# A change to a kernel

A Trainium2 kernel in Tile. Each change is traced through the code before it is run; then its result is given, and at the end why.

## The inputs

The reference program's inputs, by name, type and shape:

~~~text
L0_attn_x: float32 [8, 1024, 512]
L0_attn_norm_g: float32 [512]
L0_attn_norm_b: float32 [512]
L0_attn_Wq: float32 [512, 1024]
L0_attn_Wkv: float32 [512, 2048]
L0_attn_q_scale: float32 [64]
L0_attn_k_scale: float32 [64]
L0_attn_null_kv: float32 [16, 4, 64]
L0_attn_Wout: float32 [1024, 512]
L0_ffn_attn_mask: bool [2048, 2048]
L0_ffn_Wg: float32 [512, 16]
L0_ffn_Wq: float32 [16, 512, 64]
L0_ffn_bq: float32 [16, 64]
L0_ffn_Wkv: float32 [16, 512, 128]
L0_ffn_bkv: float32 [16, 128]
L0_ffn_Wo: float32 [16, 64, 512]
L0_ffn_bo: float32 [512]
L0_ffn_ln_g: float32 [512]
L0_ffn_ln_b: float32 [512]
~~~

## The kernel

This version passes the check below. Parts that the changes do not touch are left out, as marked.

~~~python
import collections
import math
import numpy as np
import concourse.bass as bass
import concourse.tile as tile
from concourse import mybir
from concourse._compat import with_exitstack
F32 = mybir.dt.float32
F16 = mybir.dt.float16
BF16 = mybir.dt.bfloat16
AF = mybir.ActivationFunctionType
ALU = mybir.AluOpType
AX = mybir.AxisListType
PSUM = bass.MemoryType.PSUM
DRAM = bass.MemoryType.DRAM
EPS = 1e-5
H = 16
DH = 64
N = 1024
D = 512
# ... lines 21 to 27 stand in the diff
SN = 32.0
# ... lines 29 to 35 stand in the diff
FLAG = 6.0
FPER = 2.0
LPREV = 1.0
NLAST = 5
LDUE = 13.0
LPER = 0.3
NLEAD = 4.0
RDUE = 6.0
NWAIT = 4
SMB = 4
# ... lines 46 to 58 stand in the diff
def _slopes():
    start = 2.0 ** (-2.0 ** (-(math.log2(H) - 3)))
    return np.array([start * start**i for i in range(H)], dtype=np.float32)
def shape_constants():
    tok = np.arange(N)
    kaug = np.zeros((64, N), np.float32)
    qaug = np.zeros((H, 17, N), np.float32)
    s = _slopes() * np.float32(256.0)
    hi = s.astype(np.float16).astype(np.float32)
    lo = s - hi
    for r in range(NQB):
        for half in range(2):
            row = 47 + 2 * r + half
            kaug[row] = (tok - 128 * r) / 16.0
            qaug[:, row - 47] = np.where(tok[None, :] // 128 == r, (lo if half else hi)[:, None], 0.0)
    kaug[63] = SK
    nbias = (hi + lo)[None, :, None] * ((np.array([-2, -1])[None] - 128 * np.arange(NQB)[:, None]) / 16.0)[:, None]
# ... lines 76 to 111 left out
class Event:
    def __init__(self):
        self.t, self.waiting = None, []
# ... lines 115 to 120 left out
        self.waiting = collections.deque()
    def give(self, tile, t):
        self.given[id(tile)] = t
        while self.taken and id(self.taken[0]) in self.given:
            self.free.append(self.given.pop(id(self.taken.popleft())))
        while self.waiting and self.free:
            task = self.waiting.popleft()
            self.m.resume(task, self.take(task))
    def take(self, task):
        task.floor = max(task.floor, self.free.popleft())
# ... lines 131 to 139 left out
    waiting = ()
    def __init__(self, banks, name, cap):
        self.banks, self.name, self.cap, self.held = banks, name, cap, 0
# ... lines 143 to 151 left out
        task.floor = max(task.floor, got[0])
# ... lines 153 to 156 left out
    def give(self, tile, t):
        self.held -= 1
        self.banks.idle.append((t, self.banks.index.pop(id(tile))))
class Task:
    def __init__(self, gen, due, now, last, seq):
        self.gen, self.due, self.now, self.last, self.seq = gen, due, now, last, seq
        self.floor = 0.0
    def at(self):
        return max(self.floor, self.now + LATENCY[self.last])
class Machine:
# ... lines 167 to 170 left out
        self.cur = None
    def spawn(self, gen, due=None):
        c = self.cur
        self.seq += 1
        self.alive += 1
        task = Task(gen, c.due if due is None else due, c.now if c else 0.0, c.last if c else None, self.seq)
        self.resume(task, None)
        self.cur = c
        return task
    def at(self):
        return self.cur.at()
    def set(self, ev, t=None):
        c = self.cur
        ev.t = c.at() if t is None else t
        for task in ev.waiting:
            task.floor = max(task.floor, ev.t)
            self.resume(task, None)
        self.cur = c
    def give(self, ring, tile):
        c = self.cur
        ring.give(tile, c.at())
        self.cur = c
    def resume(self, task, value):
        self.cur = task
        while True:
# ... lines 196 to 201 left out
            if isinstance(want, Event):
                if want.t is None:
                    want.waiting.append(task)
                    return
                task.floor = max(task.floor, want.t)
            elif isinstance(want, Ring):
                if want.waiting or not want.free:
                    want.waiting.append(task)
# ... lines 210 to 236 left out
    def run(self):
        while self.alive:
            best = None
            for e in ENGINES:
                f, pick = self.free[e], None
                for o in self.asked[e]:
                    start = max(f, o.want[2])
                    ring = o.want[3]
                    if ring:
                        if ring.waiting or not ring.free:
# ... lines 247 to 250 left out
                    key = (start, o.due, o.seq)
# ... lines 252 to 256 left out
            engine, cost, _, ring = task.want
            for o in engine.split("|"):
                self.asked[o].remove(task)
            if isinstance(cost, tuple) and e != "sp":
                cost = cost[engine.split("|").index(e)]
# ... lines 262 to 268 left out
            value = ring.take(task) if ring else e
            task.last, task.floor = e, 0.0
            self.resume(task, value)
@with_exitstack
def attention_block(ctx, tc, x, norm_g, norm_b, Wq, Wkv, q_scale, k_scale, null_kv, Wout, ln_g, ln_b,
                    kaug, nbias, qaug, pick, out):
    nc = InOrder(tc, ["tensor", "scalar", "vector", "gpsimd", "sync"])
    B = x.shape[0]
    NT, NS = B * NQB, B * H
    const = ctx.enter_context(tc.tile_pool(name="const", bufs=1))
    sb = ctx.enter_context(tc.tile_pool(name="sb", bufs=1))
    sm = ctx.enter_context(tc.tile_pool(name="sm", bufs=SMB))
    dr = ctx.enter_context(tc.tile_pool(name="dr", bufs=1, space=DRAM))
    ps = ctx.enter_context(tc.tile_pool(name="ps", bufs=2, space=PSUM))
    m = Machine()
    def fl(ap):
        return ap.rearrange("p a b -> p (a b)")
    def pe(n):
        return max(27.0, n / 2.4) + 3.0
    def act(n, psum=False):
        return n * 0.833 + (52.0 if psum else 93.0)
    def dve(n):
        return n / 0.96 + 69.0
    def pool(n):
        return n * 2.1 + 148.0
    def either(n):
        return dve(n), pool(n)
    def aside(n, T=NBANK, ns=None):
# ... lines 297 to 305 stand in the diff
    banks = Banks(lambda name, i: ps.tile([128, 512], F32, name=name, tag=f"bank{i}", bufs=1), 6)
# ... lines 307 to 316 stand in the diff
        "bs": ring("bs", [128, D], F32),
        "ph": ring("ph", [128, 512], F16), "pl": ring("pl", [128, 512], F16), "pf": ring("pf", [128, 512], F32),
        "qc": ring("qc", [128, N], F16, bufs=NBUF), "ka": ring("ka", [128, N], F16, bufs=NBUF),
        "sns": ring("sns", [128, NQB, H, 2], F32, bufs=3), "m0": ring("m0", [128, NQB, H], F32, bufs=3),
        "vs": ring("vs", [128, NQB, 65], F16),
        "vt": ring("vt", [128, NQB, 258], F16),
        "tT": ring("tT", [128, 128], F16, sm, bufs=4),
    }
    nc.scalar.preload_act_table_set("natural_log_exp_and_others")
    def rows(ap, width, name):
        t = const.tile([128, width], F32, name=name)
        nc.sync.dma_start(t, ap.unsqueeze(0).to_broadcast([128, width]))
        return t
    dmask = const.tile([128, 128], BF16, name="dmask")
# ... lines 331 to 351 stand in the diff
        kss = rows(k_scale, DH, "kss")
        t = m.at()
        yield "sp", copy(1 << 18), 0.0
# ... lines 355 to 370 stand in the diff
        nc.scalar.activation(y, v, AF.Ln)
        yield "act", act(width)
        nc.scalar.activation(y, y, AF.Exp, scale=-0.5)
        t = sm.tile([128, width], F32, name=tag + "t", tag=tag + "t")
        yield "pool", pool(width)
        nc.gpsimd.tensor_tensor(t, y, y, ALU.mult)
        yield "pool", pool(width)
        nc.gpsimd.tensor_tensor(t, t, v, ALU.mult)
        yield "pool", pool(width)
        nc.gpsimd.tensor_scalar(t, t, -0.5 * gain, 1.5 * gain, ALU.mult, ALU.add)
        yield "pool", pool(width)
        nc.gpsimd.tensor_tensor(y, y, t, ALU.mult)
        return y
    def on_engine(e):
        return nc.vector if e == "dve" else nc.gpsimd
    def weight(rows_, cols, name):
        return tuple(const.tile([128, rows_ // 128, cols], F16, name=name + x) for x in "hl")
    wk, wv, wq = weight(D, 1024, "wk"), weight(D, 1024, "wv"), weight(D, 1024, "wq")
    wo = weight(1024, D, "wo")
    split = {}
    WDUE = {"k0": -50.0, "v0": -48.0, "k1": -46.0, "v1": -44.0, "q0": -42.0, "q1": -40.0, "o": -10.0}
    def weights():
        turns = 0
# ... lines 394 to 400 stand in the diff
                turns += 1
                st = yield stage
                yield "sp", copy(1 << 18), 0.0
                nc.sync.dma_start(st, src[c * 128 : (c + 1) * 128, c0 : c0 + 512])
                m.spawn(split_chunk(key, w, c, o, st, stage, st))
    def weights_q():
        for c in range(4):
            stage = R[("ot", "of", "ot")[c % 3]]
            tile_ = yield stage
            st = tile_.rearrange("p a b -> p (a b)" if c % 3 != 1 else "p q s e d -> p (q s e d)").bitcast(F32)
            yield "sp", copy(1 << 19), QLOAD
            nc.sync.dma_start(st, Wq[c * 128 : (c + 1) * 128])
# ... lines 413 to 438 stand in the diff
        small = copy(1 << 13)
        nk = sb.tile([32, DH], F32, name="nk")
        for e in range(2):
            yield "sp", small, 0.0
            nc.sync.dma_start(nk[16 * e : 16 * e + 16],
                              null_kv.rearrange("(j e) (n s) d -> s e j n d", e=2, s=2)[0, e])
        nsq = sb.tile([32, DH], F32, name="nsq")
        yield "dve", dve(64)
        nc.vector.tensor_mul(nsq, nk, nk)
        nss = sm.tile([128, 1], F32, name="nss", tag="nss", bufs=1)
        nc.vector.memset(nss, 1.0)
        yield "dve", dve(64)
        nc.vector.tensor_reduce(nss[:32], nsq, AX.X, ALU.add)
        yield "dve", dve(1)
        nc.vector.tensor_scalar_max(nss, nss, 1e-24)
        nrn = yield from rsqrt(nss, 1, 0.125 * SG, "n")
        yield consts_ready
        yield "dve", dve(64)
        nc.vector.scalar_tensor_tensor(nk, nk, nrn[:32, 0:1], qks[:32], ALU.mult, ALU.mult)
        nkf = sb.tile([32, 2, DH], F16, name="nkf")
# ... lines 459 to 461 left out
        nc.vector.tensor_tensor(nkf[:, 1], nk, nkf[:, 0], ALU.subtract)
        nkt = sb.tile([128, 2 * H], F16, name="nkt")
        yield "sp", turn(32)
        nc.sync.dma_start_transpose(nkt.unsqueeze(1), fl(nkf))
        t = m.at()
        nkb = sb.tile([128, 2, 2, NPAIR, 2], F16, name="nkb")
        nc.vector.memset(nkb, 0.0)
        for e in range(2):
            for i in range(2):
# ... lines 471 to 494 stand in the diff
            nc.scalar.activation(wn[:, c, 0], p[:, : 2 * H], AF.Copy, scale=SN / (SW * SG))
            yield "dve", dve(32)
            nc.vector.scalar_tensor_tensor(wn[:, c, 1], p[:, : 2 * H], SN / (SW * SG), wn[:, c, 0], ALU.mult,
                                           ALU.subtract)
            m.give(ring_, p)
        yield "sp", copy(1 << 17), 0.0
        nc.sync.dma_start(fl(nb), nbias.unsqueeze(0).to_broadcast([128, NQB * 2 * H]))
        m.set(null_keys)
    nkv = null_kv.rearrange("h (n s) d -> s (h n) d", s=2)
    def nulls():
        small = copy(1 << 13)
# ... lines 506 to 508 left out
        nvf = sb.tile([32, 2, 65], F16, name="nvf")
        yield "act", act(64)
        nc.scalar.activation(nvf[:, 0, 0:64], nv, AF.Copy, scale=SV)
        yield "dve", dve(64)
        nc.vector.scalar_tensor_tensor(nvf[:, 1, 0:64], nv, SV, nvf[:, 0, 0:64], ALU.mult, ALU.subtract)
        nc.vector.memset(nvf[:, 0, 64:65], 1.0)
        nc.vector.memset(nvf[:, 1, 64:65], 0.0)
        nvd = dr.tile([32, 2, 65], F16, name="nvd")
# ... lines 517 to 519 left out
        nvz = dr.tile([2, 4, NQB, 2, NPAIR, 65], F16, name="nvz")
        spare = yield R["ot"]
        zero = fl(spare)[:16, : NPAIR * 65]
        yield "dve", 300
        nc.vector.memset(zero, 0.0)
        t = m.at()
        for e in range(2):
            for part, s in ((0, 0), (1, 0), (2, 1)):
                for i in range(2):
                    yield "sp", (650, 50), t
                    nc.sync.dma_start(nvz[e, part, :, i], nvs[e, s, i].unsqueeze(0).to_broadcast([NQB, NPAIR, 65]))
            yield "sp", (650, 50), t
            nc.sync.dma_start(nvz[e, 3].rearrange("q n p d -> (q n) (p d)"), zero)
        nvr = fl(spare)[:, 1024 : 1024 + NPAIR * 65].rearrange("p (a d) -> p a d", d=65)
        yield "sp", copy(1 << 17)
        nc.sync.dma_start(nvr, nvz.rearrange("e s q n p d -> (e s q n) p d"))
        pickt = const.tile([128, NQB], F16, name="pickt")
        yield "sp", small
        nc.sync.dma_start(pickt, pick)
        t = m.at()
        for pr in range(NPAIR):
            vs = yield R["vs"]
            yield "pool", 1020, t
            nc.gpsimd.tensor_tensor(vs, nvr[:, pr].unsqueeze(1).to_broadcast([128, NQB, 65]),
                                    pickt.unsqueeze(2).to_broadcast([128, NQB, 65]), ALU.mult)
            yield "sp", (475, 370)
            nc.sync.dma_start(vsel[pr], vs)
            m.give(R["vs"], vs)
        m.give(R["ot"], spare)
        m.set(null_values)
    qscr = [dr.tile([N, H * 128], F16, name=f"qscr{b}") for b in range(B)]
    kscr = [dr.tile([N, H * 128], F16, name=f"kscr{b}") for b in range(B)]
    vscr = [dr.tile([N, H * 129], F16, name=f"vscr{b}") for b in range(B)]
    oscr = [dr.tile([N, NPAIR * 256], F16, name=f"oscr{b}") for b in range(B)]
    base = [dr.tile([N, D], F32, name=f"base{b}") for b in range(B)]
    sent = collections.Counter()
    kq_sent, v_sent = [Event() for _ in range(B)], [Event() for _ in range(B)]
    o_sent = {(b, p): Event() for b in range(B) for p in range(NPAIR)}
    base_sent = {}
    def stored(what, b, ev, count):
        sent[what, b] += 1
        if sent[what, b] == count:
# ... lines 562 to 643 stand in the diff
            on_engine(e).tensor_tensor(z, z, y, op)
        m.give(R["xt"], xt)
        yield "sp", copy(1 << 18)
        nc.sync.dma_start(base[b][rs], z)
        m.give(R["z"], z)
        base_sent[T] = Event()
        m.set(base_sent[T])
    def normed(p, floor, gain, tag, keep=None):
        ss = sm.tile([128, 8], F32, name=tag + "ss", tag=tag + "ss")
        sq = yield R["sq"]
        yield "act", act(512, True)
        nc.scalar.activation(fl(sq), p, AF.Square)
        yield "dve", dve(512)
        nc.vector.tensor_reduce(ss, sq, AX.X, ALU.add)
        m.give(R["sq"], sq)
        yield "pool", pool(8)
        nc.gpsimd.tensor_scalar(ss, ss, floor, 3.0e38, ALU.max, ALU.min)
        rn = yield from rsqrt(ss, 8, gain, tag)
        if keep is not None:
            keep.append(rn)
            m.set(keep[0])
        qn = yield R["qn"]
        yield "dve", dve(512)
        nc.vector.tensor_tensor(qn, p.rearrange("p (h d) -> p h d", d=DH), rn.unsqueeze(2).to_broadcast([128, 8, DH]),
                                ALU.mult)
        m.give(bank_of.pop(id(p)), p)
        return qn
    def low_half(T, out_, v, hi):
        e = yield aside(512, T, 1113.0)
        on_engine(e).tensor_tensor(out_, v, hi, ALU.subtract)
    q_norm = {(T, half): [Event()] for T in range(NT) for half in range(2)}
    sn_sent = [Event() for _ in range(B)]
    sn_taken = [Event() for _ in range(B)]
    sns = {}
    def evac_null(T, p):
        b, tt = divmod(T, NQB)
        if tt == 0:
            sns[b] = (yield R["sns"]), (yield R["m0"])
            m.set(sn_taken[b])
# ... lines 683 to 686 left out
        nc.scalar.activation(fl(sn[:, tt]), p[:, : 2 * H], AF.Copy, scale=8.0 * SK * SW / SN)
        yield "dve", dve(32)
        nc.vector.scalar_tensor_tensor(fl(sn[:, tt]), p[:, 2 * H : 4 * H], 8.0 * SK * SW / SN, fl(sn[:, tt]),
                                       ALU.mult, ALU.add)
        m.give(bank_of.pop(id(p)), p)
        for half in range(2):
            yield q_norm[T, half][0]
            heads = slice(8 * half, 8 * half + 8)
            e = yield aside(16, T)
            on_engine(e).tensor_tensor(sn[:, tt, heads], sn[:, tt, heads],
                                       q_norm[T, half][1].unsqueeze(2).to_broadcast([128, 8, 2]), ALU.mult)
        e = yield aside(32, T)
        on_engine(e).tensor_tensor(fl(sn[:, tt]), fl(sn[:, tt]), nb[:, tt], ALU.add)
        yield "dve", dve(32)
# ... lines 701 to 712 stand in the diff
        m.give(R["kqv"], buf)
# ... lines 714 to 720 stand in the diff
        buf = yield R["kqv"]
        qo = buf[:, 0:1024].rearrange("p (h d) -> p h d", d=128)
        yield "act", act(512)
        nc.scalar.copy(qo[:, :, 64:128], qn)
        yield from low_half(T, qo[:, :, 0:64], qn, qo[:, :, 64:128])
        m.give(R["qn"], qn)
        yield "sp", copy(1 << 18)
        nc.sync.dma_start(qscr[b][rs, half * 1024 : half * 1024 + 1024], buf[:, 0:1024])
        m.give(R["kqv"], buf)
        stored("kq", b, kq_sent[b], 4 * NQB)
# ... lines 731 to 744 stand in the diff
        m.give(R["kqv"], buf)
        stored("v", b, v_sent[b], 2 * NQB)
    groups = [("k", wk, 0, evac_k), ("v", wv, 0, evac_v), ("k", wk, 1, evac_k), ("v", wv, 1, evac_v),
              ("q", wq, 0, evac_q), ("q", wq, 1, evac_q)]
    mixed = [groups[i] for i in (0, 1, 4, 2, 3, 5)]
    bank_of = {}
    def bank(T):
        if T >= NBANK:
            return R["pj"]
        return R["any"]
    def projections():
        for T in range(NT):
            b, tt = divmod(T, NQB)
            rs = slice(tt * 128, (tt + 1) * 128)
# ... lines 759 to 766 stand in the diff
                    if c == 0:
                        ring_ = bank(T)
                        p = yield "pe", pe(512), None, ring_
                        bank_of[id(p)] = ring_
                    else:
                        yield "pe", pe(512)
                    nc.tensor.matmul(p, hi, w[0][:, c, cols], start=(c == 0), stop=False)
# ... lines 774 to 783 stand in the diff
        for T in range(NT):
# ... lines 785 to 791 stand in the diff
            for c in range(4):
# ... lines 793 to 801 stand in the diff
    qgs = [sb.tile([128, N], F16, name=f"qg{i}") for i in range(NBUF)]
    rts = [sb.tile([128, 128], F16, name=f"rt{i}") for i in range(2)]
    tfs = [sb.tile([128, 8, 2 * NQB], F16, name=f"tf{i}") for i in range(4)]
    states, vts = {}, {}
    loaded, guarded = [Event() for _ in range(NS)], [Event() for _ in range(NS)]
    scored = [Event() for _ in range(NS)]
    v_loaded = [Event() for _ in range(NS // 2)]
    def first_fill():
        for i in range(NBUF):
            yield "sp", (650, 364), 0.0
            nc.sync.dma_start(kbs[i][64:128], kaug)
        for i in range(NBUF):
# ... lines 814 to 818 left out
        for t in tfs:
            nc.gpsimd.memset(fl(t), 0.0)
        m.set(filled)
    filled = Event()
    def load_head(n):
        b, h = divmod(n, H)
        cols = slice(h * 128, h * 128 + 128)
        yield filled
        yield kq_sent[b]
        if n >= NBUF:
            yield scored[n - NBUF]
        qc = yield R["qc"]
        t = m.at()
        yield "sp", turn(1024)
        nc.sync.dma_start_transpose(qc.unsqueeze(1), qscr[b][:, cols])
        tq = m.at()
        ka = yield R["ka"]
        yield "sp", turn(1024), t
        nc.sync.dma_start_transpose(ka.unsqueeze(1), kscr[b][:, cols])
        tk = m.at()
        qg, kb = qgs[n % NBUF], kbs[n % NBUF]
# ... lines 840 to 842 left out
        nc.sync.dma_start(qg[0:64], qc[64:128])
        yield "sp", (650, 364), tk
        nc.sync.dma_start(kb[0:64], ka[0:64])
        states[n] = (ka, kb, qc, qg)
        m.set(loaded[n])
    def load_values(i):
# ... lines 849 to 859 stand in the diff
    tTs = {}
    def guards():
        for n in range(NS):
            m.cur.due = n - GLEAD
            yield loaded[n]
            b, h = divmod(n, H)
            ka, kb, qc, qg = states[n]
            yield sn_sent[b]
            sn, m0 = sns[b]
            m1 = sm.tile([128, NQB], F32, name="m1", tag="m1", bufs=4)
            mx = sm.tile([128, NQB], F32, name="mx", tag="mx", bufs=4)
            left, done = [NQB + 4], Event()
            for qb in range(NQB):
                m.cur.due = n - GLEAD + qb / NQB
                q = slice(qb * 128, (qb + 1) * 128)
                prev, after = m0[:, qb, h : h + 1], None
                end = 128 * (qb + 1)
                for c0 in range(0, end, 512):
                    w = min(512, end - c0)
                    g = yield "pe", pe(w), None, R["g"]
                    nc.tensor.matmul(g[:, :w], qg[:, q], kb[:, c0 : c0 + w], start=True, stop=True)
                    if c0 + w < end:
                        later = Event()
# ... lines 883 to 889 stand in the diff
        t = m.at()
        if after:
            yield after
            t = max(t, after.t)
        yield "dve", w / 0.96 + 138.0, t
        junk = sb.tile([128, 512], BF16, name="junk", tag="junk", bufs=2)
        nc.vector.tensor_tensor_reduce(junk[:, :w], g[:, :w], gmask[:, mo : mo + w], 1.0, prev,
                                       ALU.add, ALU.max, acc)
        m.give(R["g"], g)
        if later:
            m.set(later)
        reduced(left, done)
    def reduced(left, done):
        left[0] -= 1
        if not left[0]:
            m.set(done)
    def shift(n, sn, mx, done):
        e = n % 2
        qg = states[n][3]
        yield done
        rt = rts[n % 2]
        yield "act", act(8)
        nc.scalar.activation(rt[:, 0:NQB], mx, AF.Copy, bias=LOGSP, scale=-1.0 / SK)
        m.spawn(shift_row(qg, rt, n))
        rs = sm.tile([128, NQB], F32, name="rs", tag="rs", bufs=2)
        yield "pool", pool(8)
        nc.gpsimd.tensor_scalar(rs, rt[:, 0:NQB], SK, 0.0, ALU.mult, ALU.add)
        tn = sm.tile([128, NQB, 2], F32, name="tn", tag="tn", bufs=2)
        yield "pool", pool(16)
        nc.gpsimd.tensor_tensor(tn, rs.unsqueeze(2).to_broadcast([128, NQB, 2]), sn, ALU.add)
        if n % H == H - 1:
            for ring_, t in zip(("sns", "m0"), sns.pop(n // H)):
                m.give(R[ring_], t)
        tf, tv = tfs[n % 4], fl(tn)
        yield "act", act(32)
        nc.scalar.activation(tf[:, 4 * e + 1 : 4 * e + 3], tv.unsqueeze(1).to_broadcast([128, 2, 2 * NQB]), AF.Exp,
                             scale=1.0 / SK)
        yield "act", act(16)
        nc.scalar.activation(tv, tv, AF.Exp, scale=1.0 / SK)
# ... lines 929 to 947 left out
    def scores():
        yield null_values
        for n in range(NS):
# ... lines 951 to 955 left out
            ka, kb, qc, qg = states.pop(n)
            vt, vs = vts[n // 2]
            tT = tTs.pop(n)
            for s in range(2):
# ... lines 960 to 968 left out
                for kk in range(4 * s + 4):
# ... lines 970 to 977 left out
                    sc = yield "pe", pe(w), None, R["sc"]
# ... lines 979 to 992 left out
    def weights_of(sc, w, diag, item):
# ... lines 994 to 997 left out
        ph = yield R["ph"]
        pl = yield R["pl"]
# ... lines 1000 to 1004 left out
        if m.backlog("pool", now) + w * 1.885 + 148 < m.backlog("dve", now) + dve(w) + PBIAS:
            pf = yield R["pf"]
# ... lines 1007 to 1019 left out
    def values():
        for _ in range(12 * NS):
            while not pend:
                yield more[0]
            ev, o, of, n, s, kk, _, _, vt = item = pend[0]
            m.cur.due = n + (kk / 12.0 if s == 0 else (4 + kk) / 12.0) + VDUE
            yield ev
            ph, pl = item[6:8]
# ... lines 1028 to 1042 left out
            space[0], ev = Event(), space[0]
            m.set(ev, m.cur.now)
            if last:
                m.spawn(ready(o, b, pr, e, s))
                if e == 1 and s == 1:
                    m.give(R["vt"], vt)
    ofs, of_taken = {}, collections.defaultdict(Event)
    def ready(o, b, pr, e, s):
        rd = sm.tile([128, 4], F32, name="rd", tag="rd")
        yield "dve", 90
        nc.vector.reciprocal(rd, o[:, :, 64])
        on = yield R["on"]
        yield "dve", dve(256)
        nc.vector.tensor_tensor(on, o[:, :, 0:64], rd.unsqueeze(2).to_broadcast([128, 4, DH]), ALU.mult)
        m.give(R["o"], o)
        if e == 0 and s == 0:
            ofs[b, pr] = yield R["of"]
            m.set(of_taken[b, pr])
        else:
            yield of_taken[b, pr]
        of = ofs[b, pr]
        oh = of[:, 4 * s : 4 * s + 4, 0, e]
        yield "act", act(256)
        nc.scalar.copy(oh, on)
        eng = yield aside(256, ns=631.0)
        on_engine(eng).tensor_tensor(of[:, 4 * s : 4 * s + 4, 1, e], on, oh, ALU.subtract)
        m.give(R["on"], on)
        if b == B - 1 and pr >= NLAST:
            if e == 1:
                ring_ = R[("ka", "qc")[pr % 2]]
                ot = yield ring_
                oT = ot.rearrange("p (c t) -> p c t", t=128)
                yield "sp", turn(1024)
                nc.sync.dma_start_transpose(oT, of[:, 4 * s : 4 * s + 4].rearrange("p q s e d -> p (q s e d)"))
                if s == 1:
                    m.give(R["of"], ofs.pop((b, pr)))
                turned[pr, s] = oT, ot, ring_
# ... lines 1080 to 1086 stand in the diff
    turned, o_turned = {}, {(pr, s): Event() for pr in range(NLAST, NPAIR) for s in range(2)}
# ... lines 1088 to 1094 stand in the diff
            return 16.0 * (T // NQB + 1) + FLAG + (T % NQB) * (FPER if j < -NQB else LPREV)
        return NS - 16.0 + LDUE + LPER * j
    def pairs_of(T):
        return NPAIR if T < LAST else NLAST
    def fetch(T):
        b, tt = divmod(T, NQB)
        rs = slice(tt * 128, (tt + 1) * 128)
# ... lines 1102 to 1104 left out
        yield "sp", turn(256 * np_)
        nc.sync.dma_start_transpose(ot[:, : 2 * np_], oscr[b][rs, : np_ * 256])
        ring_ = R["bs" if T < LAST else BASE_RINGS[tt]]
        bs = yield ring_
        yield "sp", copy(1 << 18), base_sent[T].t
        nc.sync.dma_start(bs, base[b][rs])
        ots[T] = ot, bs, ring_
        m.set(fetched[T])
    def add_pair(p, ring_, ot, c, pr, last):
        yield split["o", pr]
        first = p is None
        if first:
            p = yield "pe", pe(512), None, ring_
            bank_of[id(p)] = ring_
# ... lines 1119 to 1126 left out
    def outputs():
        for T in range(NT):
            m.cur.due = out_due(T)
            yield fetched[T]
            ot, bs, ring_ = ots.pop(T)
# ... lines 1132 to 1157 left out
    def finish(T, bs, ring_):
        tt = T - LAST
        half = tt // 4
# ... lines 1161 to 1171 left out
    for T in range(NT):
# ... lines 1173 to 1184 left out
    for T in range(NT):
# ... lines 1186 to 1212 left out
~~~

## The check

Each version is built for the chip and then run in the instruction-level simulator with its race detector on. The run must end, and the outputs must be finite and agree with the reference within bounds. A version can fail by a data race, a semaphore race, a deadlock, NaN or inf, wrong values, a read of memory that it has not written, or a refusal by the build. The simulator fills memory that was never written with NaN and refuses most reads of bytes that still belong to an earlier tile. Tile gives a tile its slot at its first write; tiles of one tag take their slots in the order in which the code first writes them, while other ready work may be reordered; a deadlock over slots is found when the kernel is built. The race detector takes semaphore waits and drains, with what follows from them, as order. Queue order serves between TensorE's matmuls and transposes, except in the row-tile case below; on another engine it does not order a compute instruction's write after an earlier compute instruction's read, whatever the distance. It also counts as data races, when nothing orders them, two engines on one PSUM bank and 32-partition quadrant, reads included; two matmuls from different row tiles of one tiling mode into one bank and quadrant; and two Pool instructions in which different Q7 cores both read or both write the same 16 partitions, the cores being counted from each operand's start partition. A wait on an engine's compute instruction covers its earlier compute instructions. Most reads of SBUF or PSUM bytes last written under another tensor's name are refused, padding included.

## Change 1, to the kernel above

~~~diff
--- before.py
+++ after.py
@@ -21,7 +21,6 @@
 NQB = N // 128
 NPAIR = H // 2
 SX = 256.0
-SZ = 8.0
 SW = 256.0
 SK = 16.0
 SV = 16.0
@@ -29,7 +28,7 @@
 SG = 16.0
 LOGSP = 9.0 * math.log(2.0)
 BIG = -1.0e30
-NBUF = 4
+NBUF = 5
 SKEW = 3
 GLEAD = 3.0
 PLEAD = 4.0
@@ -46,13 +45,12 @@
 NKDUE = -18.0
 POOLF = 0.5
 QLOAD = 12000.0
-NACT = 64
 EARLY = 10
 PBIAS = 0.0
 WOT = 5
 NBANK = 8
 VDUE = -0.3
-RINGS = {"pf": 3, "ph": 4, "pl": 4, "qn": 3, "kqv": 4, "nt": 2, "xt": 2, "of": 1}
+RINGS = {"pf": 3, "ph": 4, "pl": 4, "qn": 2, "kqv": 4, "nt": 3, "xt": 3, "of": 1}
 AUG0 = 111
 ENGINES = ("pe", "act", "dve", "pool", "sp")
 LATENCY = {"pe": 200.0, "act": 150.0, "dve": 130.0, "pool": 110.0, "sp": 950.0, None: 0.0}
@@ -297,9 +295,9 @@
         ns = pool(n) if ns is None else ns
         return ("dve|pool", (dve(n), ns)) if T < EARLY else ("pool", ns)
     def copy(nbytes):
-        return 475.0, nbytes / 360.0
+        return 500.0, nbytes / 300.0 + 300.0
     def turn(cols):
-        return 1240.0, cols * 0.875
+        return 1340.0, cols * 1.38
     def ring(tag, shape, dt, pool_=None, bufs=2):
         n = RINGS.get(tag, bufs)
         return Ring(m, n, lambda: (pool_ or sb).tile(shape, dt, name=tag, tag=tag, bufs=n))
@@ -307,10 +305,8 @@
     R = {
         "pj": View(banks, "pj", 3), "g": View(banks, "g", 3), "sc": View(banks, "sc", 2), "any": View(banks, "pj", 6),
         "o": ring("o", [128, 4, 65], F32, ps),
-        "xt": ring("xt", [128, D], F32), "xn": ring("xn", [128, D], F32, bufs=1),
-        "z": ring("z", [128, D], F32), "zg": ring("zg", [128, D], F32, bufs=1),
-        "natx": ring("natx", [128, 2, D], F16, bufs=1), "natz": ring("natz", [128, 2, D], F16, bufs=1), "ntx": ring("ntx", [128, 8, 128], F16),
-        "ntz": ring("ntz", [128, N], F16),
+        "xt": ring("xt", [128, D], F32, bufs=3), "z": ring("z", [128, D], F32, bufs=3),
+        "nat": ring("nat", [128, 2, D], F16), "nt": ring("nt", [128, N], F16, bufs=3),
         "qn": ring("qn", [128, 8, DH], F32), "sq": ring("sq", [128, 8, DH], F32, bufs=1),
         "kqv": ring("kqv", [128, 8 * 129], F16), "on": ring("on", [128, 4, DH], F32),
         "of": ring("of", [128, NQB, 2, 2, DH], F16), "ot": ring("ot", [128, 16, 128], F16),
@@ -331,21 +327,27 @@
     nc.gpsimd.memset(dmask, BIG)
     nc.gpsimd.affine_select(out=dmask, in_=dmask, pattern=[[-1, 128]], compare_op=ALU.is_gt, fill=0.0, base=0,
                             channel_multiplier=1)
-    gmask = const.tile([128, N], BF16, name="gmask")
-    nc.gpsimd.memset(gmask[:, : N - 128], 0.0)
-    nc.gpsimd.memset(gmask[:, N - 128 :], BIG)
-    nc.gpsimd.affine_select(out=gmask[:, N - 128 :], in_=gmask[:, N - 128 :], pattern=[[1, 128]],
+    gmask = const.tile([128, 896], BF16, name="gmask")
+    nc.gpsimd.memset(gmask[:, :768], 0.0)
+    nc.gpsimd.memset(gmask[:, 768:], BIG)
+    nc.gpsimd.affine_select(out=gmask[:, 768:], in_=gmask[:, 768:], pattern=[[1, 128]],
                             compare_op=ALU.is_gt, fill=0.0, base=0, channel_multiplier=-1)
     m.free["pool"] = 3000.0
     m.free["act"] = 2000.0
     m.free["sp"] = 600.0
     consts_ready = Event()
     def constants():
-        nonlocal gz, bz, gl, bl, qks
-        yield "sp", copy(1 << 18), 0.0
-        gz = rows(norm_g, D, "gz")
-        yield "sp", copy(1 << 18), 0.0
-        bz = rows(norm_b, D, "bz")
+        nonlocal gl, bl, qks
+        yield "sp", copy(1 << 11), 0.0
+        nc.sync.dma_start(gw, norm_g.rearrange("(c p) -> p c", p=128))
+        yield "sp", copy(1 << 11), 0.0
+        nc.sync.dma_start(bw, norm_b.rearrange("(c p) -> p c", p=128))
+        t = m.at()
+        yield "pool", 150, t
+        nc.gpsimd.tensor_scalar(gw, gw, SW, 0.0, ALU.mult, ALU.add)
+        nc.gpsimd.memset(offset_s, SX)
+        nc.gpsimd.memset(offset_m, 0.0)
+        m.set(gains_ready)
         yield "sp", copy(1 << 15), 0.0
         qks = rows(q_scale, DH, "qks")
         yield "sp", copy(1 << 15), 0.0
@@ -355,16 +357,20 @@
         gl = rows(ln_g, D, "gl")
         yield "sp", copy(1 << 18), 0.0
         bl = rows(ln_b, D, "bl")
-        yield "dve", 335, t
-        nc.vector.tensor_scalar_mul(gz, gz, SZ)
-        yield "dve", 335, t
-        nc.vector.tensor_scalar_mul(bz, bz, SZ)
+        tg = m.at()
         yield "dve", dve(64), t
         nc.vector.tensor_mul(qks, qks, kss)
         yield "dve", dve(64)
         nc.vector.tensor_scalar_mul(qks, qks, 8.0)
+        yield "dve", 335, tg
+        nc.vector.tensor_scalar_mul(gl, gl, 1.0 / SX)
         m.set(consts_ready)
-    gz = bz = gl = bl = qks = None
+    gl = bl = qks = None
+    gw = const.tile([128, D // 128], F32, name="gw")
+    bw = const.tile([128, D // 128], F32, name="bw")
+    offset_s = const.tile([128, 128], F16, name="offset_s")
+    offset_m = const.tile([128, 1024], F16, name="offset_m")
+    gains_ready, offset_ready = Event(), Event()
     def rsqrt(v, width, gain, tag):
         y = sm.tile([128, width], F32, name=tag + "y", tag=tag + "y", bufs=8 if tag[0] == "q" else SMB)
         yield "act", act(width)
@@ -394,7 +400,7 @@
         for key, w, src, c0, o in (("k0", wk, Wkv, 0, 0), ("v0", wv, Wkv, 1024, 0), ("k1", wk, Wkv, 512, 512),
                                    ("v1", wv, Wkv, 1536, 512), ("o", wo, Wout, 0, 0)):
             if key == "o":
-                yield x_ready[min(WOT, NT - 1)]
+                yield z_ready[min(WOT, NT - 1)]
             for c in range(w[0].shape[1]):
                 m.cur.due = WDUE[key]
                 stage = R[("pf", "bs", "pf", "bs", "pf")[turns % 5]]
@@ -413,26 +419,58 @@
             for half in range(2):
                 m.spawn(split_chunk(f"q{half}", wq, c, 512 * half, st[:, 512 * half : 512 * half + 512], stage, tile_),
                         WDUE[f"q{half}"])
+            yield gains_ready
+            if c == 0:
+                po = []
+                for half in range(2):
+                    po.append((yield "pe", 900.0, max(m.at(), gains_ready.t), R["any"]))
+            for half in range(2):
+                if c or half:
+                    yield "pe", 900.0
+                nc.tensor.matmul(po[half], bw[:, c : c + 1].to_broadcast([128, 128]),
+                                 st[:, 512 * half : 512 * half + 512], start=(c == 0), stop=(c == 3))
+            used_by_pe(c, stage, tile_)
+        for half in range(2):
+            cols = slice(512 * half, 512 * half + 512)
+            hi = yield R["ph"]
+            yield "act", act(512, True)
+            nc.scalar.activation(hi, po[half], AF.Copy, scale=SW)
+            yield "act", act(512)
+            nc.scalar.copy(offset_m[0:1, cols], hi[0:1])
+            yield "dve", dve(512)
+            nc.vector.scalar_tensor_tensor(offset_m[32:33, cols], po[half][32:33], SW, hi[32:33], ALU.mult,
+                                           ALU.subtract)
+            m.give(R["ph"], hi)
+            m.give(R["any"], po[half])
+        m.set(offset_ready)
+    def used_by_pe(c, stage, tile_):
+        staged[id(tile_), "q", c] += 1
+        if staged[id(tile_), "q", c] == 3:
+            m.give(stage, tile_)
     staged = collections.Counter()
     def split_chunk(key, w, c, o, st, stage, tile_):
         hi, lo = w[0][:, c, o : o + 512], w[1][:, c, o : o + 512]
+        if key[0] == "q":
+            yield gains_ready
+        gain = gw[:, c : c + 1] if key[0] == "q" else SW
         yield "act", act(512)
-        nc.scalar.activation(hi, st, AF.Copy, scale=SW)
-        e = yield "dve|pool", (dve(512), 2.0 * pool(512))
+        nc.scalar.activation(hi, st, AF.Copy, scale=gain)
+        e = yield "dve|pool", (dve(512), 2.0 * pool(512)) if key[0] != "q" else (dve(512), 1.0e9)
         if e == "dve":
-            nc.vector.scalar_tensor_tensor(lo, st, SW, hi, ALU.mult, ALU.subtract)
+            nc.vector.scalar_tensor_tensor(lo, st, gain, hi, ALU.mult, ALU.subtract)
         else:
             nc.gpsimd.tensor_scalar(st, st, SW, 0.0, ALU.mult, ALU.add)
             nc.gpsimd.tensor_tensor(lo, st, hi, ALU.subtract)
-        staged[id(tile_), key[0], c] += 1
-        if key[0] != "q" or staged[id(tile_), key[0], c] == 2:
+        if key[0] == "q":
+            used_by_pe(c, stage, tile_)
+        else:
             m.give(stage, tile_)
         m.set(split[key, c])
     for key, n in (("k0", 4), ("v0", 4), ("k1", 4), ("v1", 4), ("q0", 4), ("q1", 4), ("o", 8)):
         for c in range(n):
             split[key, c] = Event()
     vsel = [dr.tile([128, NQB, 65], F16, name=f"vsel{pr}") for pr in range(NPAIR)]
-    wn = const.tile([128, D // 128, 2, 2 * H], F16, name="wn")
+    wn = const.tile([128, D // 128 + 1, 2, 2 * H], F16, name="wn")
     nb = const.tile([128, NQB, 2 * H], F32, name="nb")
     null_keys, null_values = Event(), Event()
     def null_weights():
@@ -471,24 +509,28 @@
                 yield "sp", small, t
                 nc.sync.dma_start(fl(nkb[64 * e : 64 * e + 64, i, e]), nkt[64 * i : 64 * i + 64, 16 * e : 16 * e + 16])
         t = m.at()
-        for c in range(4):
+        for c in range(5):
             turned_ = []
-            for i in range(2):
-                for half in range(2):
-                    yield split[f"q{half}", c]
+            for src in ((wq[0][:, c], wq[1][:, c]) if c < 4 else (offset_m,)):
+                if c < 4:
+                    for half in range(2):
+                        yield split[f"q{half}", c]
+                else:
+                    yield offset_ready
                 wt = yield R["ka"]
                 yield "sp", turn(1024)
-                nc.sync.dma_start_transpose(wt.rearrange("p (j r) -> p j r", r=128), wq[i][:, c])
+                nc.sync.dma_start_transpose(wt.rearrange("p (j r) -> p j r", r=128), src)
                 turned_.append(wt)
                 t = max(t, m.at())
-            hi, lo = (wt.rearrange("p (j r) -> p j r", r=128) for wt in turned_)
+            ws = [wt.rearrange("p (j r) -> p j r", r=128) for wt in turned_]
             ring_ = bank(0)
             p = yield "pe", 24 * pe(4), t, ring_
             for j in range(NPAIR):
                 o = p[:, 4 * j : 4 * j + 4]
-                nc.tensor.matmul(o, hi[:, j], nkb[:, 0, :, j], start=True, stop=False)
-                nc.tensor.matmul(o, hi[:, j], nkb[:, 1, :, j], start=False, stop=False)
-                nc.tensor.matmul(o, lo[:, j], nkb[:, 0, :, j], start=False, stop=True)
+                nc.tensor.matmul(o, ws[0][:, j], nkb[:, 0, :, j], start=True, stop=False)
+                nc.tensor.matmul(o, ws[0][:, j], nkb[:, 1, :, j], start=False, stop=c == 4)
+                if c < 4:
+                    nc.tensor.matmul(o, ws[1][:, j], nkb[:, 0, :, j], start=False, stop=True)
             for wt in turned_:
                 m.give(R["ka"], wt)
             yield "act", act(32, True)
@@ -562,82 +604,53 @@
             m.set(ev)
     def proj_due(T):
         return -16.0 - PLEAD + 2.0 * T
-    x_ready, z_ready = [Event() for _ in range(NT)], [Event() for _ in range(NT)]
-    nts, ntzs = {}, {}
-    def norm_stats(v, tag, eps):
-        st = sm.tile([128, nc.vector.BN_STATS_DIM], F32, name=tag + "st", tag=tag + "st")
-        yield "dve", dve(512)
-        nc.vector.bn_stats(st, v)
-        mv = sm.tile([128, nc.vector.BN_AGGR_DIM], F32, name=tag + "mv", tag=tag + "mv")
-        yield "dve", 75
-        nc.vector.bn_aggr(mv, st)
-        ve = sm.tile([128, 1], F32, name=tag + "ve", tag=tag + "ve")
-        yield "dve", 69
-        nc.vector.tensor_scalar_add(ve, mv[:, 1:2], eps)
-        return mv, ve
-    def standardize(T, y, v, mv, r):
-        if 0 < T < NACT:
-            nm = sm.tile([128, 1], F32, name="nm", tag="nm")
-            yield "pool", pool(1)
-            nc.gpsimd.tensor_scalar(nm, mv[:, 0:1], r[:, 0:1], -1.0, ALU.mult, ALU.mult)
-            yield "act", 707.0
-            nc.scalar.activation(y, v, AF.Identity, bias=nm, scale=r)
-        else:
-            yield "dve", 456
-            nc.vector.tensor_scalar(y, v, mv[:, 0:1], r[:, 0:1], ALU.subtract, ALU.mult)
+    z_ready = [Event() for _ in range(NT)]
+    nts, scales = {}, {}
     def normalize(T):
         b, tt = divmod(T, NQB)
         rs = slice(tt * 128, (tt + 1) * 128)
         xt = yield R["xt"]
         yield "sp", copy(1 << 18)
         nc.sync.dma_start(xt, x[b, rs])
-        mv1, ve = yield from norm_stats(xt, "l1", EPS)
-        r1 = yield from rsqrt(ve, 1, SX, "l1")
-        xn = yield R["xn"]
-        yield from standardize(T, xn, xt, mv1, r1)
-        m.spawn(halves(T, xn))
-        mv2, ve = yield from norm_stats(xn, "l2", EPS * SX * SX)
-        r2 = yield from rsqrt(ve, 1, 1.0, "l2")
+        st = sm.tile([128, nc.vector.BN_STATS_DIM], F32, name="st", tag="st")
+        yield "dve", dve(512)
+        nc.vector.bn_stats(st, xt)
+        mv = sm.tile([128, nc.vector.BN_AGGR_DIM], F32, name="mv", tag="mv")
+        yield "dve", 75
+        nc.vector.bn_aggr(mv, st)
+        ve = sm.tile([128, 4], F32, name="ve", tag="ve")
+        cv, ck = SV / (SX * SX * SX * SW), (1e-12 * SW) ** 2
+        yield "pool", 4 * pool(1)
+        for i, (f, o) in enumerate(((1.0, EPS), (1.0 + EPS, EPS * EPS), ((1.0 + EPS) * cv, EPS * EPS * cv),
+                                    (ck, EPS * ck))):
+            nc.gpsimd.tensor_scalar(ve[:, i : i + 1], mv[:, 1:2], f, o, ALU.mult, ALU.add)
+        r = yield from rsqrt(ve[:, 0:2], 2, SX, "l")
+        nm = sm.tile([128, 1], F32, name="nm", tag="nm")
+        yield "pool", pool(1)
+        nc.gpsimd.tensor_scalar(nm, mv[:, 0:1], r[:, 1:2], -1.0, ALU.mult, ALU.mult)
+        z = yield R["z"]
+        yield "act", 707.0
+        nc.scalar.activation(z, xt, AF.Identity, bias=nm, scale=r[:, 1:2])
+        sc = sm.tile([128, 2], F32, name="scl", tag="scl", bufs=8)
+        yield "pool", 2 * pool(1)
+        nc.gpsimd.tensor_scalar(sc[:, 0:1], ve[:, 2:3], r[:, 0:1], r[:, 1:2], ALU.mult, ALU.mult)
+        nc.gpsimd.tensor_scalar(sc[:, 1:2], ve[:, 3:4], r[:, 1:2], r[:, 1:2], ALU.mult, ALU.mult)
+        scales[T] = sc
+        nat = yield R["nat"]
+        yield "act", act(512)
+        nc.scalar.copy(nat[:, 0], z)
+        e = yield aside(512, T)
+        on_engine(e).tensor_tensor(nat[:, 1], z, nat[:, 0], ALU.subtract)
+        ring_z = R["qc" if T < NWAIT else "nt"]
+        buf = yield ring_z
+        nt = buf.rearrange("p (c t) -> p c t", t=128)
+        yield "sp", turn(1024)
+        nc.sync.dma_start_transpose(nt, fl(nat))
+        m.give(R["nat"], nat)
+        nts[T] = nt, buf, ring_z
+        m.set(z_ready[T])
         yield consts_ready
-        z = yield R["z"]
-        yield from standardize(T, z, xn, mv2, r2)
-        yield split_x[T]
-        m.give(R["xn"], xn)
-        zg = yield R["zg"]
-        e = yield aside(512, T)
-        on_engine(e).tensor_tensor(zg, z, gz, ALU.mult)
-        z_t = m.at()
-        e = yield aside(512, T)
-        on_engine(e).tensor_tensor(zg, zg, bz, ALU.add)
         m.spawn(residual(T, z, xt, b, rs), m.cur.due + RDUE)
-        nat = yield R["natz"]
-        yield "act", act(512)
-        nc.scalar.copy(nat[:, 0], zg)
-        e = yield aside(512, T)
-        on_engine(e).tensor_tensor(nat[:, 1], zg, nat[:, 0], ALU.subtract)
-        m.give(R["zg"], zg)
-        ring_z = R["qc" if T < NWAIT else "ntz"]
-        buf = yield ring_z
-        ntz = buf.rearrange("p (c t) -> p c t", t=128)
-        yield "sp", turn(1024)
-        nc.sync.dma_start_transpose(ntz, fl(nat))
-        m.give(R["natz"], nat)
-        ntzs[T] = ntz, buf, ring_z
-        m.set(z_ready[T])
-    split_x = [Event() for _ in range(NT)]
-    def halves(T, xn):
-        nat = yield R["natx"]
-        yield "act", act(512)
-        nc.scalar.copy(nat[:, 0], xn)
-        e = yield aside(512, T)
-        on_engine(e).tensor_tensor(nat[:, 1], xn, nat[:, 0], ALU.subtract)
-        m.set(split_x[T])
-        ntx = yield R["ntx"]
-        yield "sp", turn(1024)
-        nc.sync.dma_start_transpose(ntx, fl(nat))
-        m.give(R["natx"], nat)
-        nts[T] = ntx
-        m.set(x_ready[T])
     def residual(T, z, xt, b, rs):
         for y, op in ((gl, ALU.mult), (bl, ALU.add), (xt, ALU.add)):
             e = yield aside(512, T)
@@ -701,12 +714,13 @@
         nc.vector.tensor_reduce(m0[:, tt], sn[:, tt], AX.X, ALU.max)
         stored("n", b, sn_sent[b], NQB)
     def evac_k(p, b, rs, half):
-        qn = yield from normed(p, (1e-12 * SX * SW) ** 2, SK, "k")
+        T = b * NQB + rs.start // 128
+        qn = yield from normed(p, scales[T][:, 1:2], SK, "k")
         buf = yield R["kqv"]
         ko = buf[:, 0:1024].rearrange("p (h d) -> p h d", d=128)
         yield "act", act(512)
         nc.scalar.copy(ko[:, :, 0:64], qn)
-        yield from low_half(b * NQB + rs.start // 128, ko[:, :, 64:128], qn, ko[:, :, 0:64])
+        yield from low_half(T, ko[:, :, 64:128], qn, ko[:, :, 0:64])
         m.give(R["qn"], qn)
         yield "sp", copy(1 << 18)
         nc.sync.dma_start(kscr[b][rs, half * 1024 : half * 1024 + 1024], buf[:, 0:1024])
@@ -714,7 +728,7 @@
         stored("kq", b, kq_sent[b], 4 * NQB)
     def evac_q(p, b, rs, half):
         T = b * NQB + rs.start // 128
-        qn = yield from normed(p, (1e-12 * SZ * SW) ** 2, 1.0, f"q{half}", q_norm[T, half])
+        qn = yield from normed(p, (1e-12 * SX * SW) ** 2, 1.0, f"q{half}", q_norm[T, half])
         yield consts_ready
         e = yield aside(512, T, 1000.0)
         on_engine(e).tensor_tensor(qn, qn, qks.unsqueeze(1).to_broadcast([128, 8, DH]), ALU.mult)
@@ -731,14 +745,15 @@
     def evac_v(p, b, rs, half):
         buf = yield R["kqv"]
         vo = buf.rearrange("p (h d) -> p h d", d=129)
+        vs = scales[b * NQB + rs.start // 128][:, 0:1]
         pv = p.rearrange("p (h d) -> p h d", d=DH)
         t = m.at()
         yield "pool", 42
         nc.gpsimd.memset(vo[:, :, 128:129], 1.0)
-        yield "act", act(512, True), t
-        nc.scalar.activation(vo[:, :, 64:128], pv, AF.Copy, scale=SV / (SX * SW))
+        yield "act", act(512, True) + 93.0, t
+        nc.scalar.activation(vo[:, :, 64:128], pv, AF.Copy, scale=vs)
         yield "dve", dve(512)
-        nc.vector.scalar_tensor_tensor(vo[:, :, 0:64], pv, SV / (SX * SW), vo[:, :, 64:128], ALU.mult, ALU.subtract)
+        nc.vector.scalar_tensor_tensor(vo[:, :, 0:64], pv, vs, vo[:, :, 64:128], ALU.mult, ALU.subtract)
         m.give(bank_of.pop(id(p)), p)
         yield "sp", copy(1 << 18)
         nc.sync.dma_start(vscr[b][rs, half * 8 * 129 : (half + 1) * 8 * 129], buf)
@@ -759,8 +774,10 @@
             for i, (name, w, half, evac) in enumerate(mixed if T else groups):
                 m.cur.due = proj_due(T) + i / 3.0
                 cols = slice(half * 512, half * 512 + 512)
-                yield (z_ready if name == "q" else x_ready)[T]
-                nt = ntzs[T][0] if name == "q" else nts[T]
+                yield z_ready[T]
+                nt = nts[T][0]
+                if name == "q":
+                    yield offset_ready
                 for c in range(4):
                     yield split[name + str(half), c]
                     hi, lo = nt[:, c], nt[:, 4 + c]
@@ -774,10 +791,11 @@
                     yield "pe", pe(512)
                     nc.tensor.matmul(p, hi, w[1][:, c, cols], start=False, stop=False)
                     yield "pe", pe(512)
-                    nc.tensor.matmul(p, lo, w[0][:, c, cols], start=False, stop=(c == 3))
+                    nc.tensor.matmul(p, lo, w[0][:, c, cols], start=False, stop=(c == 3 and name != "q"))
+                if name == "q":
+                    yield "pe", pe(512)
+                    nc.tensor.matmul(p, offset_s, offset_m[:, cols], start=False, stop=True)
                 m.spawn(evac(p, b, rs, half))
-                if i == (4 if T else 3):
-                    m.give(R["ntx"], nts.pop(T))
             m.set(projected[T])
     projected = [Event() for _ in range(NT)]
     def null_scores():
@@ -785,7 +803,7 @@
             m.cur.due = proj_due(T) + (2.0 if T else 4.0)
             yield null_keys
             yield projected[T]
-            nt, buf, ring_z = ntzs.pop(T)
+            nt, buf, ring_z = nts.pop(T)
             ring_ = bank(T)
             p = yield "pe", 8 * pe(64), None, ring_
             bank_of[id(p)] = ring_
@@ -793,9 +811,10 @@
                 hi, lo = nt[:, c], nt[:, 4 + c]
                 if c == 3:
                     nc.tensor.matmul(p[:, : 2 * H], lo, wn[:, c, 0], start=False, stop=False)
-                nc.tensor.matmul(p[:, : 4 * H], hi, fl(wn[:, c]), start=(c == 0), stop=(c == 3))
+                nc.tensor.matmul(p[:, : 4 * H], hi, fl(wn[:, c]), start=(c == 0), stop=False)
                 if c < 3:
                     nc.tensor.matmul(p[:, : 2 * H], lo, wn[:, c, 0], start=False, stop=False)
+            nc.tensor.matmul(p[:, : 4 * H], offset_s, fl(wn[:, 4]), start=False, stop=True)
             m.spawn(evac_null(T, p))
             m.give(ring_z, buf)
     kbs = [sb.tile([128, N], F16, name=f"kb{i}") for i in range(NBUF)]
@@ -849,11 +868,11 @@
         b, pr = divmod(i, NPAIR)
         yield v_sent[b]
         vt = yield R["vt"]
-        yield "sp", (475, 1468)
+        yield "sp", (600, 3400)
         nc.sync.dma_start(vt, vscr[b][:, pr * 258 : (pr + 1) * 258].rearrange("(k p) c -> p k c", p=128))
         yield null_values
         vs = yield R["vs"]
-        yield "sp", (475, 370), max(null_values.t, m.cur.floor)
+        yield "sp", (600, 1500), max(null_values.t, m.cur.floor)
         nc.sync.dma_start(vs, vsel[pr])
         vts[i] = vt, vs
         m.set(v_loaded[i])
@@ -883,7 +902,7 @@
                         m.spawn(masked(g, w, 0, prev, None, m1[:, qb : qb + 1], left, done, later))
                         prev, after = m1[:, qb : qb + 1], later
                     else:
-                        m.spawn(masked(g, w, N - end + c0, prev, after, mx[:, qb : qb + 1], left, done))
+                        m.spawn(masked(g, w, 896 - w, prev, after, mx[:, qb : qb + 1], left, done))
             m.spawn(shift(n, sn[:, :, h], mx, done), n - GLEAD - 3.0)
         m.set(guards_done)
     def masked(g, w, mo, prev, after, acc, left, done, later=None):
@@ -1080,7 +1099,7 @@
                 m.set(o_turned[pr, s])
         elif e == 1 and s == 1:
             dst = oscr[b][:, pr * 256 : (pr + 1) * 256]
-            yield "sp", (475, 1456)
+            yield "sp", (520, 2000)
             nc.sync.dma_start(dst.rearrange("(q p) c -> p q c", p=128), of.rearrange("p q s e d -> p q (s e d)"))
             m.give(R["of"], ofs.pop((b, pr)))
             m.set(o_sent[b, pr])
@@ -1088,7 +1107,7 @@
     fetched = [Event() for _ in range(NT)]
     ots = {}
     LAST = NT - NQB
-    BASE_RINGS = ("bs", "xt", "z", "bs", "xt", "z", "xn", "zg")
+    BASE_RINGS = ("bs", "xt", "z", "bs", "xt", "z", "xt", "z")
     def out_due(T):
         j = T - LAST
         if j < 0:
~~~

### Trace

1. Hunks in order.
- Constants: `SZ`, `NACT` go; `NBUF` 4→5 (`qc`, `ka`, `kbs`, `qgs`); `RINGS` `qn` 2, `xt` 3.
- `copy`/`turn` and the later DMA costs: schedule model only.
- Rings: `xn`, `zg`, `natx`, `natz`, `ntx`, `ntz` replaced by `nat` (2), `nt` (3); `z` 3.
- `gmask` 1024→896 columns, offset `896 - w`.
- `constants`: `gw`, `bw` [128,4] loaded, `gw *= SW`, `offset_s`, `offset_m` memset, `gl /= SX`.
- `weights`: waits on `z_ready`.
- `weights_q`: fp32 bias matmuls into two `any` banks, then `offset_m` rows 0 and 32; stage given on the third use.
- `split_chunk`: pointer gain for q.
- `null_weights`: fifth chunk `wn[:, 4]`.
- `normalize`: one standardisation, `ve` [128,4], `scl`.
- `evac_k/q/v`: new floors and scale.
- `projections`, `null_scores`: closing offset matmul.
- `BASE_RINGS`.

2. SBUF per partition. Removed: xn 2, zg 2, natx 2, natz 2, ntx 4, ntz 4, gz+bz 4, one qn 2, gmask 0.25 = 22.25 KiB. Added: xt 2, z 2, nat 4, nt 6, four NBUF buffers 8, offset_m 2, offset_s 0.25, wn 128 B, small tiles: about 24.5 KiB. Growth is near 2.3 KiB; the `sm` and const totals cannot be formed fully.

3. Normalisation arithmetic. LN of LN: var1 = v/(v+ε), so z = (x−μ)/sqrt(v(1+ε)+ε²), which is `ve[:,1]`. r = SX/sqrt(ve), so `z` = SX·z_true, and `gl/SX` restores the residual. K/V need xn_true = z·sqrt(ve1)/(SX·sqrt(ve0)). `sc[:,0]` = ve1·cv·r0·r1 = cv·SX²·sqrt(ve1/ve0) = SV/(SX·SW)·sqrt(ve1/ve0), and p = SX·SW·z_true@W, so V comes out as SV·xn@W. K is L2-normalised, so only the floor matters: ck·ve0·r1² = (1e-12·SW·SX)²·ve0/ve1, about 4e-15, positive. The two pointer scalars are both fp32. fp16 range: |z| stays below 256·sqrt(512) ≈ 5800.

4. Q path. wq = gw·Wq with gw = SW·g, so p = SX·SW·(z⊙g)@Wq. `bw[:, c:c+1].to_broadcast([128,128])` as lhsT gives b@Wq in every partition. Row 0 holds the fp16 high part of SW·b@Wq, row 32 the remainder, and the other rows keep the memset 0. `offset_s` = SX everywhere sums them to SX·SW·b@Wq, matching the floor `(1e-12*SX*SW)**2`. `hi[32:33]` and `po[32:33]` start in the same quadrant; one PSUM input only. Is `st` altered under the fp32 matmul? The pool branch rewrites `st` in place, but cost 1e9 for q steers to DVE; the choosing lines are partly left out.

5. Null scores. For c=4, `offset_m` transposed gives rows as columns: `wn[0,4]` and `wn[32,4]` hold scaled offsets, other partitions 0. `offset_s` sums over partitions, times SX, in the same scale as z·wn. Two matmuls, `stop=c == 4`. Each j opens with `start=True`, clearing bank bits after the previous j's group is done; data stay. In `null_scores` trip 0 starts over `[:, :64]` and the offset matmul closes over the same 64 columns. `evac_null` keeps `8*SK*SW/SN`: the old score carried SZ·SN with norm 1/(SZ·SW·|q|), the new SX·SN with 1/(SX·SW·|q|). The factor cancels.

6. `gmask`. qb=0: w=128, mo=768, columns 768–895 are the triangle. qb=3: w=512, mo=384, the last 128 are the triangle. qb=4: first chunk mo=0 reads 0–511, zeros; second w=128. qb=7: second w=512. All inside 896.

7. Loads of `gw`/`bw`: `"(c p) -> p c"` has element stride 128 in the last dim. The Trainium skill's DMA page says a strided last dim lowers to one descriptor per element: 512 four-byte descriptors on the sync queue, far below 65,535. Whether the builder refuses such a pattern, the Trainium skill does not say.

8. Order of `bw`, `offset_*`. `gains_ready` is set after the writes are traced, and readers yield on it; Tile supplies the waits. The offset matmuls wait on `offset_ready`. `offset_m` is written by Pool (memset), ACT (row 0), DVE (row 32), all on one tile, ordered by dependency.

9. PSUM bank hazard on `po`. ACT reads all of `po[half]`; DVE reads `po[half][32:33]` but also `hi`, which ACT wrote in that read, so DVE waits for it. The two halves are separate banks. Two of 6 banks are held through four loads; the View cap `any` is 6.

10. Stage rings. `("ot","of","ot")[c%3]`: c=0 ot, 1 of, 2 ot, 3 ot. `ot` has 2 slots. c=3 needs a release: tile 0 is given after two splits plus `used_by_pe(0)`, which follows c=0's matmuls in the same generator, before c=3. `nulls` also holds one `ot` as `spare`, released independently of wq. No cycle shows. The banks `po` need: projections for T=0 take k0, v0, k1, v1 banks, whose evacuations need `scales` (set before `z_ready`) and not `offset_ready`, so banks return.

11. `ka` and `qc` rings. `null_weights` holds two `ka` of 5. `qc` holds T=0..3 `nt` until `null_scores`, which needs `null_keys` (needs `offset_ready`) and `projected[T]`; `load_head` needs `kq_sent` after all eight T. With 5 slots and 4 held, and `nt` 3 slots for T=4..6, T=7 waits for T=4's null score, which needs nothing from T=7.

12. Slot sharing of `sm` tags, which, `tT` apart, the Machine does not model. `scl` bufs=8: readers `evac_v`/`normed` of T. Write for T+8 precedes `nat`; normalize is bounded by `xt`/`z` (3), released by `residual`, and by `nat` (2) and `nt`. At most `nt` 3 + `nat` 2 + `z` few ahead of projection: T+8 needs xt, so T+5's residual has run, so T+5 has its `nt` slot, so T+2's null score has been traced, after `projected[T+2]`. Evacuations of T hold banks and are traced earlier by due time; two further tiles take 12 banks of cap 3–6, with `give` after the `sc` reads in `evac_v`, and after the floor read in `normed`. Banks are not FIFO, but the margin is ample. `ve`, `mv`, `ly` have 4 slots against 3 concurrent normalizes (`xt`).

13. Pool accesses. The four `ve` column writes, and the two `sc` writes, run in-partition from partition 0, each core on its own 16 partitions. The floor as pointer with immediate 3e38 on Pool reads `sc` at partition 0. `rsqrt(ve[:,0:2])` reads columns already written; `ve[:,2:4]` are written in the same loop.

14. `BASE_RINGS`: bs 2 uses (2 slots), xt 3 (3), z 3 (3) for the last eight tiles. The counts equal the slot counts. `qn` at 2: holders need `kqv` and `consts_ready` only; a task waiting for `qn` holds a bank, while `qn` holders have given theirs.

15. `NBUF`=5: `kbs[n%5]` reuse waits `scored[n-5]`. `rts` (2) and `tfs` (4) depend on GLEAD lookahead; guards may now run a head further, but `InOrder` tracing plus Tile dependencies apply; lines 929–947 that consume `tf`/`tT` (ring of 4) are left out.

16. Weighing. The arithmetic, masks and ring counts close. Open risks: a build refusal (SBUF growth, strided `gw` load, broadcast fp32 stationary operand), then a slot deadlock under the new schedule. The riskiest new access is the fp32 matmul reading `st`, closed by `used_by_pe` giving the stage only on the third use. The forecast is a pass.

Verdict before the run: it passes the check (chance of passing: 62 in 100).

### Result

The version deadlocked.

~~~text
DeadlockException: Deadlock detected!
Tile scl_911 (needed by I-913, InstTensorScalarPtr from kernel.py::92) is waiting for a slot of tag 'scl' (without tag= or offset=, a tile's tag is its name) of pool 'sm' (bufs=8); all of that tag's slots are held by scl_234, scl_313, scl_569, scl_599, scl_618, scl_740, scl_773, scl_808.
Tile pj_1074 (needed by I-1075, InstMatmult from kernel.py::92) is waiting for a slot of tag 'bank5' of pool 'ps' (bufs=1); all of that tag's slots are held by pj_932.
If the tiles on a line above must be live at the same time, raise bufs= for their tag or give some of them another tag.
  line 1228, in kernel: with tile.TileContext(nc) as tc:
~~~

## Trying a fix

`scl_911`, first written by I-913, finds all eight `scl` slots held, from `scl_234` to `scl_808`; `pj_932` and `pj_1074` belong to the `bank5` line, likely a consequence of the blocked write. The added `scl` tile with `bufs=8` is the fault. It is written before `nat` and `buf` are taken, and `evac_k` and `evac_v` read it much later. T=0..3 take `qc` slots and T=4..6 take the three `nt` slots, with no null score needed, so their residuals can free every `xt`. T=7..9 then take the three `xt` and `z` slots and reach `scl`. Ten scales can precede tile 0's last reader. T=10 needs T=7's residual, hence T=4's null score and projections. The repair must supply ten slots; writing later would prolong `ve` and `r`, which have four.

~~~diff
--- before.py
+++ after.py
@@ -632,5 +632,5 @@
         yield "act", 707.0
         nc.scalar.activation(z, xt, AF.Identity, bias=nm, scale=r[:, 1:2])
-        sc = sm.tile([128, 2], F32, name="scl", tag="scl", bufs=8)
+        sc = sm.tile([128, 2], F32, name="scl", tag="scl", bufs=10)
         yield "pool", 2 * pool(1)
         nc.gpsimd.tensor_scalar(sc[:, 0:1], ve[:, 2:3], r[:, 0:1], r[:, 1:2], ALU.mult, ALU.mult)
~~~

Ten slots cover T=0..9 before any projection has ended. From T=10 on, `projected[T-6]` precedes the write, and with at most six banks the evacuations of T-10 must be past their scale reads. Two more slots cost a few dozen bytes per partition, even padded. The Machine's order does not depend on `bufs` here, so no new order arises. The open risk is a second fault that this early deadlock hid, in SBUF space, `tfs`, or the left-out lines. Chance of passing: 73 in 100.

The patched version passed the check.

The run confirms that ten `scl` slots pass the check; twelve or a shorter lead was not tried, and the patched version was not run on a chip. The patch cures the fault for the check and adds no wait; it gives up only two small slots. "The repair must supply ten slots" is too strong: holding `normalize` back could also do, though no such version was run. "Must be past their scale reads" is not proven: each task frees its own bank, so the oldest could linger.

## Why change 1 failed

The deciding rule comes from the message and the check: tiles of one tag that are live together cannot exceed `bufs`, and no `Ring` holds `normalize` back for `scl`. A reader in another task is no fault by itself; the lead of the writer decides. The body of `InOrder` is not printed, so it is inferred that it keeps each engine's instructions in traced order and that the waiting write thereby also holds back the readers that would free a slot. Before the change no such tile existed: `evac_k` and `evac_v` took the constants `(1e-12 * SX * SW) ** 2` and `SV / (SX * SW)`.

On a chip. The build stops while the instructions are being ordered, so no program exists and nothing reaches a chip.

The trace in hindsight. Step 12 examined `scl` and closed it falsely. Its chain was "T+8 needs xt, so T+5's residual has run, so T+5 has its `nt` slot, so T+2's null score has been traced". The last link treats every tile as waiting for a used slot of the 3-slot `nt` ring. The printed line `ring_z = R["qc" if T < NWAIT else "nt"]` with `NWAIT = 4` sends T=0 to 3 to `qc`, a fact step 11 had already noted.

For T=0 the chain gives only that T=5 holds its buffer, which needs no null score. "The margin is ample" was never recounted for the first trips. The same step's "traced earlier by due time" was unsupported too: the printed `key = (start, o.due, o.seq)` puts the start time before the due time, and lines 252 to 256, which follow it, are left out. Step 16 inherited this and ranked slot deadlock after a build refusal; the patched version was built and passed with every other slot count unchanged.

To carry over. When a change adds a fixed-`bufs` tile that one task writes and a later task reads, outside the rings that throttle the schedule, count how far the writer can lead the last reader on the first trips, where start-up exceptions such as `T < NWAIT` lengthen that lead.
